# Pacing of the indirect scatter and gather DMAs that the Pool queue issues in the rank and attend stages

A Trainium2 kernel in raw Bass, reviewed for correctness before it was run.

## The reference

~~~python
import numpy as np
import jax
import jax.numpy as jnp
def _softmax(x, axis=-1):
    return jax.nn.softmax(x, axis=axis)
def _gelu(x):
    return jax.nn.gelu(x, approximate=True)
def _silu(x):
    return jax.nn.silu(x)
def _sigmoid(x):
    return jax.nn.sigmoid(x)
def _layernorm(x, axis=-1, eps=1e-05):
    m = jnp.mean(x, axis=axis, keepdims=True)
    v = jnp.var(x, axis=axis, keepdims=True)
    return (x - m) / jnp.sqrt(v + eps)
def _scatter_add(tgt, idx, src, axis=0):
    return tgt.at[idx].add(src)
def _segment_sum(src, seg, n):
    return jax.ops.segment_sum(src, seg, n)
kernel_name = 'mk_gnn_resnorm_d1_gnn_r8_84e603'
def setup_inputs(seed: int=0):
    np.random.seed(seed)
    _w = jnp.asarray
    def _rec_inputs():
        import jax
        import jax.numpy as jnp
        _gk = jax.random.key(seed)
        x = -0.0003713 + 1 * jax.random.normal(jax.random.fold_in(_gk, 1), (6250, 128), jnp.float32)
        _s = jax.random.randint(jax.random.fold_in(_gk, 2), (50000,), 0, 6250, jnp.int32)
        _d = jax.random.randint(jax.random.fold_in(_gk, 3), (50000,), 0, 6250, jnp.int32)
        _loop = jnp.arange(6250, dtype=jnp.int32)
        src = jnp.concatenate([_s, _d, _loop])
        dst = jnp.concatenate([_d, _s, _loop])
        _o = jnp.argsort(dst, stable=True)
        src = src[_o]
        dst = dst[_o]
        edge_attr_128 = 9.41057e-06 + 1 * jax.random.normal(jax.random.fold_in(_gk, 11), (106250, 128), jnp.float32)
        return (x, src, dst, edge_attr_128)
    x, src, dst, edge_attr_128 = _rec_inputs()
    def _L0_gnn_setup():
        import jax, jax.numpy as jnp
        import numpy as np
        HIDDEN = 128
        HEADS = 8
        HEAD_DIM = HIDDEN // HEADS
        N_NODES = 12500
        N_EDGES = 200000
        key = jax.random.key(seed)
        ks = jax.random.split(key, 12)
        s = 1.0 / np.sqrt(HIDDEN)
        inp = {'x': jax.random.normal(ks[0], (N_NODES, HIDDEN), dtype=jnp.float32), 'edge_index': jax.random.randint(ks[1], (2, N_EDGES), 0, N_NODES, dtype=jnp.int32), 'edge_emb': jax.random.normal(ks[2], (N_EDGES, HIDDEN), dtype=jnp.float32), 'q_w': jax.random.uniform(ks[3], (HIDDEN, HIDDEN), jnp.float32, -s, s), 'q_b': jax.random.uniform(ks[4], (HIDDEN,), jnp.float32, -s, s), 'k_w': jax.random.uniform(ks[5], (HIDDEN, HIDDEN), jnp.float32, -s, s), 'k_b': jax.random.uniform(ks[6], (HIDDEN,), jnp.float32, -s, s), 'v_w': jax.random.uniform(ks[7], (HIDDEN, HIDDEN), jnp.float32, -s, s), 'v_b': jax.random.uniform(ks[8], (HIDDEN,), jnp.float32, -s, s), 'out_w': jax.random.uniform(ks[9], (HIDDEN, HIDDEN), jnp.float32, -s, s), 'out_b': jax.random.uniform(ks[10], (HIDDEN,), jnp.float32, -s, s), 'eb_w': jax.random.uniform(ks[11], (HEADS, HIDDEN), jnp.float32, -s, s), 'eb_b': jnp.zeros((HEADS,), dtype=jnp.float32)}
        return inp
    _L0_gnn_all = _L0_gnn_setup()
    _L0_gnn_in = {k: v for k, v in _L0_gnn_all.items() if k in ('q_w', 'q_b', 'k_w', 'k_b', 'v_w', 'v_b', 'out_w', 'out_b', 'eb_w', 'eb_b')}
    del _L0_gnn_all
    return {'x': x, 'src': src, 'dst': dst, 'edge_attr_128': edge_attr_128, 'L0_gnn_q_w': _L0_gnn_in['q_w'], 'L0_gnn_q_b': _L0_gnn_in['q_b'], 'L0_gnn_k_w': _L0_gnn_in['k_w'], 'L0_gnn_k_b': _L0_gnn_in['k_b'], 'L0_gnn_v_w': _L0_gnn_in['v_w'], 'L0_gnn_v_b': _L0_gnn_in['v_b'], 'L0_gnn_out_w': _L0_gnn_in['out_w'], 'L0_gnn_out_b': _L0_gnn_in['out_b'], 'L0_gnn_eb_w': _L0_gnn_in['eb_w'], 'L0_gnn_eb_b': _L0_gnn_in['eb_b']}
def reference(x, src, dst, edge_attr_128, L0_gnn_q_w, L0_gnn_q_b, L0_gnn_k_w, L0_gnn_k_b, L0_gnn_v_w, L0_gnn_v_b, L0_gnn_out_w, L0_gnn_out_b, L0_gnn_eb_w, L0_gnn_eb_b):
    import jax
    import jax.numpy as jnp
    def _L0_gnn_ref(x, edge_index, edge_emb, q_w, q_b, k_w, k_b, v_w, v_b, out_w, out_b, eb_w, eb_b):
        import jax, jax.numpy as jnp
        import numpy as np
        HIDDEN = 128
        HEADS = 8
        HEAD_DIM = HIDDEN // HEADS
        N_NODES = 12500
        N_EDGES = 200000
        n = x.shape[0]
        q = (x @ q_w.T + q_b).reshape(n, HEADS, HEAD_DIM)
        k = (x @ k_w.T + k_b).reshape(n, HEADS, HEAD_DIM)
        v = (x @ v_w.T + v_b).reshape(n, HEADS, HEAD_DIM)
        row, col = (edge_index[0], edge_index[1])
        scores = jnp.einsum('ehd,ehd->eh', q[row], k[col]) / jnp.sqrt(jnp.float32(HEAD_DIM))
        scores = scores + edge_emb @ eb_w.T + eb_b
        seg_max = jax.ops.segment_max(scores, row, num_segments=n)
        exp_scores = jnp.exp(scores - seg_max[row])
        seg_sum = jax.ops.segment_sum(exp_scores, row, num_segments=n)
        attn = exp_scores / (seg_sum[row] + 1e-10)
        weighted_v = attn[..., None] * v[col]
        out = jax.ops.segment_sum(weighted_v, row, num_segments=n)
        out = out.reshape(n, HIDDEN)
        return out @ out_w.T + out_b
    edge_index = jnp.stack([src, dst])
    x = _layernorm(x + _L0_gnn_ref(x, edge_index, edge_attr_128, L0_gnn_q_w, L0_gnn_q_b, L0_gnn_k_w, L0_gnn_k_b, L0_gnn_v_w, L0_gnn_v_b, L0_gnn_out_w, L0_gnn_out_b, L0_gnn_eb_w, L0_gnn_eb_b), axis=-1)
    return x
_drawn_inputs = setup_inputs
def setup_inputs(seed=0):
    import zlib
    import numpy as np
    out = dict(_drawn_inputs(seed))
    spreads = {'L0_gnn_eb_b': (0.0, 0.8)}
    factors = {'L0_gnn_q_b': 8.0, 'L0_gnn_k_b': 8.0}
    for name, (base, spread) in spreads.items():
        noise = np.random.default_rng([zlib.crc32(name.encode()), seed]).standard_normal(out[name].shape)
        drawn = base * np.exp(spread * noise) if base else spread * noise
        out[name] = jnp.asarray(drawn.astype(out[name].dtype))
    for name, factor in factors.items():
        out[name] = (out[name] * factor).astype(out[name].dtype)
    return out
~~~

## The kernel before

This version passed the check below.

Parts that the change does not touch are left out, as marked.

~~~python
from contextlib import ExitStack
import concourse.bass as bass
import concourse.mybir as mybir
P = 128
F32, BF16, I32 = mybir.dt.float32, mybir.dt.bfloat16, mybir.dt.int32
ALU = mybir.AluOpType
ACT = mybir.ActivationFunctionType
AX = mybir.AxisListType
ds = bass.ds
N, D = 6250, 128
E = 106250
H = 8
DH = D // H
EPS = 1e-5
BN = P - 1
B = -(-N // BN)
BC = B + 2
G = 8
EC = E // P
REST = E - EC * P
SI = -(-(EC + 1) // (2 * G)) * 2
CI = SI * G
T = -(-((E + B * (P - 1)) // P) // (2 * G)) * (2 * G)
ST = T // G
ROWS = T * P + G * P
RW = 16
W = H + D
MT = -(-T // P)
MW = H + W
TRASH = B * P + P
BIG = 1.0e30
GH = G * H
FB = 5
# ... lines 34 to 37 left out
def build(nc, x, src, dst, edge, q_w, q_b, k_w, k_b, v_w, v_b, out_w, out_b, eb_w, eb_b, out):
    kv_dram = nc.dram_tensor("kv_rows", [N, 2 * D], F32, kind="Internal").ap()
    rec_dram = nc.dram_tensor("sorted_records", [ROWS, RW], I32, kind="Internal").ap()
    piece_dram = nc.dram_tensor("pieces", [T, W], F32, kind="Internal").ap()
    ends_dram = nc.dram_tensor("segment_ends", [H, T, 4], F32, kind="Internal").ap()
    merge_dram = nc.dram_tensor("merge_rows", [TRASH + MT * P, MW], F32, kind="Internal").ap()
    with ExitStack() as keep:
        sb = lambda name, shape, dt: keep.enter_context(nc.sbuf_tensor(name, shape, dt))
        c = {
# ... lines 47 to 56 left out
            "carrier": keep.enter_context(nc.semaphore("carrier")),
# ... lines 58 to 60 left out
        with ExitStack() as queries:
            q3 = queries.enter_context(nc.sbuf_tensor("q3", [P, B, 3, D], BF16))
            with ExitStack() as ranks:
                rsb = lambda name, shape, dt: ranks.enter_context(nc.sbuf_tensor(name, shape, dt))
# ... lines 65 to 78 left out
def allocators(nc, ctx, stage):
    return (lambda name, shape, dt: ctx.enter_context(nc.sbuf_tensor(f"{stage}_{name}", shape, dt)),
            lambda name, shape, dt: ctx.enter_context(nc.psum_tensor(f"{stage}_{name}", shape, dt)),
            lambda name: ctx.enter_context(nc.semaphore(f"{stage}_{name}")))
# ... lines 83 to 242 left out
def prepare(nc, c, r, q3, cnt, x, kv_dram, rec_dram, merge_dram):
    S = B // FB
    CS = SI // S
# ... lines 246 to 252 left out
    with ExitStack() as ctx:
# ... lines 254 to 286 left out
        def _(pool):
# ... lines 288 to 301 left out
            def step(k, u):
# ... lines 303 to 307 left out
                if not start(k, u):
                    pool.wait_ge(q_part2, s)
                pool.sem_inc(c["carrier"], 1)
                pool.tensor_tensor(q_left[:], q_out[:, u], part(0), ALU.subtract).then_inc(q_rest, 1)
                pool.wait_ge(q_rest, s + 1)
                pool.tensor_copy(part(1), q_left[:]).then_inc(q_part1, 1)
                pool.wait_ge(q_part1, s + 1)
                pool.sem_inc(c["carrier"], 1)
                pool.tensor_tensor(part(2), q_left[:], part(1), ALU.subtract).then_inc(q_part2, 1)
            in_pairs(pool, step, S)
# ... lines 318 to 320 left out
        def _(pe):
# ... lines 322 to 326 left out
            def step(k, u):
# ... lines 328 to 337 left out
                for i, part in enumerate(parts):
                    for w in range(2):
                        count_step(s * CS + 2 * i + w, w)
                    for what, j in part:
# ... lines 342 to 351 left out
                        if j == FB - 1:
                            mm.then_inc(ready, 1)
            pe.sem_inc(hot_used, 1)
            pe.wait_ge(zeroed, 1)
            pe.matmul(cnt_ps[:, 0:BC], zerob[:], zerob[:, 0:BC], start=True, stop=False)
# ... lines 357 to 419 left out
def tables(nc, c, r, cnt):
    with ExitStack() as ctx:
# ... lines 422 to 444 left out
        def _(dve):
# ... lines 446 to 455 left out
            then(dve.tensor_tensor_scan(last[:], onesb[:], tiles[:], 0.0, ALU.mult, ALU.add))
            dve.sem_inc(last_known, 1)
            then(dve.tensor_tensor(tiles[:], last[:], tiles[:], ALU.subtract))
            then(dve.scalar_tensor_tensor(first[:, 0:B], tiles[:], float(P), tot_ps[:, 256:256 + B], ALU.mult, ALU.add))
            then(dve.tensor_copy(r["start_a"][:], first[:]))
            then(dve.tensor_tensor(r["start_r"][:], first[:], r["start_a"][:], ALU.subtract))
            dve.wait_ge(summed, 2)
            then(dve.tensor_copy(lastc[0:B, :], turn_ps[0:B, 0:1]))
            then(dve.tensor_scalar(ended[0:B, :], iota_t[0:B, :], lastc[0:B, 0:1], None, ALU.is_ge))
            dve.sem_inc(step_done, 1)
            dve.wait_ge(summed, 3)
            then(dve.tensor_scalar(c["bucket_of"][:].rearrange("a (k t) -> a k t", k=2), bkt_ps[0:1, :, 0:half],
                                   float(B - 1), None, ALU.min))
        @block.tensor
        def _(pe):
            pe.matmul(tot_ps[:, 0:BC], c["ones"][:], cnt[:], start=True, stop=True)
            pe.matmul(tot_ps[:, 256:256 + BC], c["belowf"][:], cnt[:], start=True, stop=True).then_inc(summed, 1)
            pe.wait_ge(last_known, 1)
            pe.transpose(turn_ps[0:B, 0:P], last[:], c["ident"][:]).then_inc(summed, 1)
            pe.wait_ge(step_done, 1)
            for k in range(2):
                mm = pe.matmul(bkt_ps[0:1, k, 0:half], c["ones"][0:B, 0:1], ended[0:B, k * half:(k + 1) * half],
                               start=True, stop=True)
            mm.then_inc(summed, 1)
def in_fours(eng, step, steps):
    whole = (steps - 4) // 4
    for k in range(2):
        for v in range(4):
            step(k, v)
    with eng.Fori(2, whole) as k:
        for v in range(4):
            step(k, v)
    for s in range(4 * whole, steps):
        step(s // 4, s % 4)
def tile_hots(dve, c, r, hot_lo, hot_hi, s, part):
    at = ds(s * G, G)
    if part == "lo":
        return dve.tensor_tensor(hot_lo, bcast(c["iota_r"][:], 1, G), bcast(r["lo"][:, at], 2, P), ALU.is_equal)
    return dve.tensor_tensor(hot_hi, bcast(c["iota_r"][:, 0:BC], 1, G), bcast(r["hi"][:, at], 2, BC), ALU.is_equal)
def rank(nc, c, r, edge, rec_dram):
    ahead = lambda k, v: (k, v + 1) if v < 3 else (k + 1, 0)
    behind = lambda k, v: (k, v - 1) if v > 0 else (k - 1, 3)
    fixed = lambda k: isinstance(k, int)
    until = lambda k, v, n: fixed(k) and 4 * k + v < n
    last = lambda k, v: fixed(k) and 4 * k + v == SI - 1
    with ExitStack() as ctx:
        sb, psum, sem = allocators(nc, ctx, "rank")
        edges = sb("edges", [P, 2, G, D], F32)
        edges_t = sb("edges_t", [P, 2, G, P], F32)
        hot_lo = sb("hot_lo", [P, 4, G, P], BF16)
        hot_hi = sb("hot_hi", [P, 4, G, BC], BF16)
        hot_lo_t = sb("hot_lo_t", [P, 4, G, P], BF16)
        before = sb("before", [P, 2, G, P], BF16)
        next_a = sb("next_a", [P, 2, G + 1, BC], BF16)
        next_r = sb("next_r", [P, 2, G + 1, BC], BF16)
        bias_t = sb("bias_t", [GH, 2, P], F32)
        picked = sb("picked", [P, G, BC], F32)
        slotf = sb("slotf", [P, G], F32)
        slot = sb("slot", [P, G], I32)
        within = sb("within", [P, G], I32)
        tile8 = sb("tile8", [P, G], I32)
        group = sb("group", [P, G], I32)
        row = sb("row", [P, 4, G], I32)
        record = sb("record", [P, 4, G, RW], I32)
        turn_ps = psum("turn_ps", [P, G, P], BF16)
        edge_ps = psum("edge_ps", [P, 2, 4, P], F32)
        next_ps = psum("next_ps", [P, 512], F32)
        same_ps = psum("same_ps", [P, 2, 4, P], F32)
        slot_ps = psum("slot_ps", [P, 512], F32)
        bias_ps = psum("bias_ps", [P, 512], F32)
        edges_in = [sem(f"edges_in{u}") for u in range(2)]
        scattered = [sem(f"scattered{v}") for v in range(4)]
        bias_t_kept = sem("bias_t_kept")
        edges_turned, edges_kept, bias_ready = map(sem, ("edges_turned", "edges_kept", "bias_ready"))
        hot_ready, lo_turned, lo_kept, same_ready, before_ready = map(
            sem, ("hot_ready", "lo_turned", "lo_kept", "same_ready", "before_ready"))
        next_ready, next_a_kept, next_r_kept, slots_ready = map(
            sem, ("next_ready", "next_a_kept", "next_r_kept", "slots_ready"))
        picked_ready, slotf_ready, slot_ready, bits_ready, joined, rows_ready, meta_kept, table_ready = map(
            sem, ("picked_ready", "slotf_ready", "slot_ready", "bits_ready", "joined", "rows_ready", "meta_kept", "table_ready"))
        block = ctx.enter_context(nc.Block())
        LAST = SI - 1
        tail = EC - LAST * G
        assert 0 < tail < G and SI % 4 == 0 and G * BC + GH <= 512
        in_sixteenths = lambda k, v: 16 * (2 * k + v // 2 + 1) + (16 if last(k, v) else 0)
        @block.sync
        def _(sp):
            by_col = edge[0:EC * P, :].rearrange("(p j) d -> p j d", p=P)
            first = lambda k: isinstance(k, int) and k == 0
            end = lambda k, u: isinstance(k, int) and k == SI // 2 - 1 and u == 1
            def step(k, u):
                if not first(k):
                    sp.wait_ge(edges_turned, 2 * (2 * (k - 1) + u) + 2)
                if end(k, u):
                    sp.dma_start(edges[:, u, 0:tail, :], by_col[:, LAST * G:EC, :]).then_inc(edges_in[u], 16)
                    sp.dma_start(edges[0:REST, u, tail, :], edge[EC * P:E, :]).then_inc(edges_in[u], 16)
                else:
                    sp.dma_start(edges[:, u, :, :], by_col[:, ds((2 * k + u) * G, G), :]).then_inc(edges_in[u], 16)
            in_pairs(sp, step, SI)
        @block.gpsimd
        def _(pool):
            def step(k, v):
                s = 4 * k + v
                pool.wait_ge(rows_ready, s + 1)
                pool.wait_ge(meta_kept, s + 1)
                pool.sem_inc(c["carrier"], 1)
                for t in range(G):
                    pool.indirect_dma_start(rec_dram[:, :], bass.IndirectOffsetOnAxis(ap=row[:, v, t:t + 1], axis=0),
                                            record[:, v, t, :], None).then_inc(scattered[v], 16)
            in_fours(pool, step, SI)
            for v in range(4):
                pool.wait_ge(scattered[v], 16 * G * (SI // 4))
        @block.tensor
        def _(pe):
            def turn_lo(k, v):
                s = 4 * k + v
                pe.wait_ge(hot_ready, s + 1)
                if not until(k, v, 1):
                    pe.wait_ge(lo_kept, s)
                for t in range(G):
                    mm = pe.transpose(turn_ps[:, t, :], hot_lo[:, v, t, :], c["identb"][:])
                mm.then_inc(lo_turned, 1)
            def turn_edges(k, v):
                s, u = 4 * k + v, v % 2
                pe.wait_ge(edges_in[u], in_sixteenths(k, v))
                for q in range(2):
                    if not until(k, v, 1):
                        pe.wait_ge(edges_kept, 2 * s - 1 + q)
                    for t in range(4):
                        mm = pe.transpose(edge_ps[:, q, t, :], edges[:, u, 4 * q + t, :], c["ident"][:])
                    mm.then_inc(edges_turned, 1)
            def count_up(k, v):
                s, u = 4 * k + v, v % 2
                if until(k, v, 1):
                    pe.wait_ge(table_ready, 2)
                else:
                    pe.wait_ge(next_r_kept, s)
                base = lambda part: bcast(part[:, 1 - u, G, :], 1, G + 1)
                table = next_ps[:, 0:(G + 1) * BC].rearrange("p (t b) -> p t b", t=G + 1)
                pe.matmul(table, c["identb"][:], base(next_a), start=True, stop=False)
                pe.matmul(table, c["identb"][:], base(next_r), start=False, stop=False)
                for t in range(G):
                    mm = pe.matmul(table[:, t + 1:, :], hot_lo[:, v, t, :], bcast(hot_hi[:, v, t, :], 1, G - t),
                                   start=False, stop=(t == G - 1))
                mm.then_inc(next_ready, 1)
            def same(k, v):
                s = 4 * k + v
                pe.wait_ge(lo_kept, s + 1)
                for q in range(2):
                    if not until(k, v, 1):
                        pe.wait_ge(before_ready, 2 * s - 1 + q)
                    for t in range(4):
                        mm = pe.matmul(same_ps[:, q, t, :], hot_lo_t[:, v, 4 * q + t, :], hot_lo_t[:, v, 4 * q + t, :],
                                       start=True, stop=True)
                    mm.then_inc(same_ready, 1)
            def biases(k, v):
                s, u = 4 * k + v, v % 2
                pe.wait_ge(edges_kept, 2 * s + 2)
                pe.sem_inc(c["carrier"], 1)
                if not until(k, v, 1):
                    pe.wait_ge(bias_t_kept, s)
                    pe.sem_inc(c["carrier"], 1)
                o = bias_ps[0:GH, 0:P]
                pe.matmul(o, c["b_eb"][:], c["ones"][0:1, :], start=True, stop=False)
                for t in range(G):
                    mm = pe.matmul(o, c["w_eb"][:, t, :], edges_t[:, u, t, :], start=False, stop=(t == G - 1))
                mm.then_inc(bias_ready, 1)
            def slots(k, v):
                s, u = 4 * k + v, v % 2
                pe.wait_ge(before_ready, 2 * s + 2)
                pe.wait_ge(next_r_kept, s + 1)
                if not until(k, v, 1):
                    pe.wait_ge(picked_ready, s)
                for t in range(G):
                    o = slot_ps[:, t * BC:(t + 1) * BC]
                    pe.matmul(o, hot_lo_t[:, v, t, :], next_a[:, u, t, :], start=True, stop=False)
                    pe.matmul(o, hot_lo_t[:, v, t, :], next_r[:, u, t, :], start=False, stop=False)
                    pe.matmul(o, before[:, u, t, :], hot_hi[:, v, t, :], start=False, stop=True)
                pe.wait_ge(bias_t_kept, s + 1)
                pe.sem_inc(c["carrier"], 1)
                pe.transpose(slot_ps[:, G * BC:G * BC + GH], bias_t[:, u, :], c["ident"][0:GH, 0:GH]).then_inc(slots_ready, 1)
            def step(k, v):
                if not last(k, v):
                    turn_lo(*ahead(k, v))
                count_up(k, v)
                same(k, v)
                if not last(k, v):
                    turn_edges(*ahead(k, v))
                biases(k, v)
                if not until(k, v, 1):
                    slots(*behind(k, v))
            turn_lo(0, 0)
            turn_edges(0, 0)
            in_fours(pe, step, SI)
            slots((SI - 1) // 4, (SI - 1) % 4)
        @block.scalar
        def _(act):
            def keep_lo(k, v):
                s = 4 * k + v
                act.wait_ge(lo_turned, s + 1)
                if not until(k, v, 4):
                    act.wait_ge(slots_ready, s - 3)
                act.copy(hot_lo_t[:, v], turn_ps[:]).then_inc(lo_kept, 1)
            def keep_edges(k, v):
                s, u = 4 * k + v, v % 2
                for q in range(2):
                    act.wait_ge(edges_turned, 2 * s + q + 1)
                    if not until(k, v, 2):
                        act.wait_ge(bias_ready, s - 1)
                    act.copy(edges_t[:, u, 4 * q:4 * q + 4, :], edge_ps[:, q]).then_inc(edges_kept, 1)
            def step(k, v):
                s, u = 4 * k + v, v % 2
                if not last(k, v):
# ... lines 669 to 682 left out
        def _(dve):
# ... lines 684 to 700 left out
            def pick(k, v):
                s = 4 * k + v
                dve.wait_ge(slots_ready, s + 1)
                if not until(k, v, 4):
                    dve.wait_ge(scattered[v], 16 * G * k)
                dve.tensor_copy(record[:, v, :, H:H + 3], r["meta"][:, ds(s * G, G), :])
                dve.tensor_copy(record[:, v, :, 0:H].bitcast(F32),
# ... lines 708 to 744 left out
            dve.tensor_copy(next_r[:, 1, G, :], r["start_r"][:]).then_inc(table_ready, 1)
            in_fours(dve, step, SI)
            for s in (SI - 2, SI - 1):
                pick(s // 4, s % 4)
                place(s // 4, s % 4, False)
def buckets(nc, c, engine, s, lo, hi):
    _, values = nc.values_load_multi_w_load_instructions(
        c["bucket_of"][0:1, ds(s * G + lo, hi - lo)], engines=[engine], min_val=0, max_val=B - 1,
        skip_runtime_bounds_check_because="count() bounds them by a min with B - 1")
    return values
def attend(nc, c, q3, acc, kv_dram, rec_dram, piece_dram, ends_dram):
    off = lambda k, v, d: (k + (v + d) // 4, (v + d) % 4)
    fixed = lambda k: isinstance(k, int)
    inside = lambda k, v: not fixed(k) or 0 <= 4 * k + v < ST
    until = lambda k, v, n: fixed(k) and 4 * k + v < n
    used = lambda k, v: 2 * k + v // 2
    banks = [range(0, 3), range(3, 6), range(6, G)]
    NB = len(banks)
    def whole_run(eng, step):
        for s in range(-4, 0):
            step(s // 4, s % 4)
        in_fours(eng, step, ST)
        for s in range(ST, ST + 4):
            step(s // 4, s % 4)
    with ExitStack() as ctx:
        sb, psum, sem = allocators(nc, ctx, "attend")
        rec = sb("rec", [P, 4, G, RW], I32)
        kv = sb("kv", [P, 4, G, 2 * D], F32)
        keyf = sb("keyf", [P, 4, G, H], F32)
        row_b = sb("row_b", [P, 4, G], BF16)
        row_s = sb("row_s", [P, 4, G], BF16)
        key_t = sb("key_t", [GH, 4, P], F32)
        reset = sb("reset", [GH, 2, P + 1], F32)
        begun = sb("begun", [GH, 1], F32)
        carried = sb("carried", [GH, P], F32)
        keep = sb("keep", [P, G], F32)
        row_k = sb("row_k", [P, G], BF16)
        off2 = sb("off2", [P, 2, 4, P], BF16)
        hot_t = sb("hot_t", [P, 2, G, P], BF16)
        hot_b = sb("hot_b", [P, P, G], BF16)
        hot = sb("hot", [P, 2, G, P], F32)
        prod = sb("prod", [P, 2, 4, D], F32)
        score = sb("score", [P, 4, G, H], F32)
        run_max = sb("run_max", [GH, P], F32)
        seg_max = sb("seg_max", [GH, 2, P], F32)
        wv = sb("wv", [P, 4, G, W], F32)
        piece = sb("piece", [1, 2, G, W], F32)
        ends = sb("ends", [GH, 2, 4], F32)
        neg_row = sb("neg_row", [P, 1], F32)
        key_ps = psum("key_ps", [P, 512], F32)
        seg_ps = psum("seg_ps", [P, 512], F32)
        lo_ps = psum("lo_ps", [P, 4, P], F32)
        q_ps = psum("q_ps", [P, 2, 4, P], F32)
        sum_ps = psum("sum_ps", [P, NB, 512], F32)
        rec_in = [sem(f"rec_in{v}") for v in range(4)]
        kv_in = [sem(f"kv_in{v}") for v in range(4)]
        ends_out = [sem(f"ends_out{u}") for u in range(2)]
        pieces_out = [sem(f"pieces_out{u}") for u in range(2)]
        cleared, keys_ready, keys_turned, keys_kept, same_ready, reset_ready, begun_ready = map(
            sem, ("cleared", "keys_ready", "keys_turned", "keys_kept", "same_ready", "reset_ready", "begun_ready"))
        carried_ready, keep_ready, row_ready, hot_b_ready, hot_ready, lo_turned, squared, hot_t_ready = map(
            sem, ("carried_ready", "keep_ready", "row_ready", "hot_b_ready", "hot_ready", "lo_turned",
                  "squared", "hot_t_ready"))
        q_ready, prod_ready, dot_ready, score_ready, turned, run_ready, max_ready, rel_ready = map(
            sem, ("q_ready", "prod_ready", "dot_ready", "score_ready", "turned", "run_ready", "max_ready", "rel_ready"))
        exp_ready, weighted, sums_ready, summed, piece_kept, ends_kept = map(
            sem, ("exp_ready", "weighted", "sums_ready", "summed", "piece_kept", "ends_kept"))
        block = ctx.enter_context(nc.Block())
        @block.sync
        def _(sp):
            def load(k, v):
                s = 4 * k + v
                if not until(k, v, 4):
                    sp.wait_ge(score_ready, s - 3)
                    sp.sem_inc(c["carrier"], 1)
                    sp.wait_ge(kv_in[v], 16 * G * k)
                    sp.sem_inc(c["carrier"], 1)
                sp.dma_start(rec[:, v], rec_dram[ds(s * (G * P), G * P), :].rearrange("(p t) w -> p t w", t=G)
                             ).then_inc(rec_in[v], 16)
            def store_ends(k, v):
                s, u = 4 * k + v, v % 2
                sp.wait_ge(ends_kept, s + 1)
                sp.dma_start(ends_dram[:, ds(s * G, G), :].rearrange("h t w -> t h w"), ends[:, u, :]).then_inc(ends_out[u], 16)
            def store_pieces(k, v):
                s, u = 4 * k + v, v % 2
                sp.wait_ge(piece_kept, NB * (s + 1))
                sp.dma_start(piece_dram[ds(s * G, G), :].rearrange("(a t) w -> a t w", a=1), piece[:, u]
                             ).then_inc(pieces_out[u], 16)
            def step(k, v):
                for d, each in ((4, load), (-1, store_ends), (-4, store_pieces)):
                    if inside(*off(k, v, d)):
                        each(*off(k, v, d))
            whole_run(sp, step)
            for u in range(2):
                sp.wait_ge(pieces_out[u], 16 * (ST // 2))
                sp.wait_ge(ends_out[u], 16 * (ST // 2))
        @block.gpsimd
        def _(pool):
            def step(k, v):
                s = 4 * k + v
                if not until(k, v, 4):
                    pool.wait_ge(weighted, s - 3)
                pool.wait_ge(rec_in[v], 16 * (k + 1))
                pool.sem_inc(c["carrier"], 1)
                for t in range(G):
                    pool.indirect_dma_start(kv[:, v, t, :], None, kv_dram[:, :],
                                            bass.IndirectOffsetOnAxis(ap=rec[:, v, t, H + 2:H + 3], axis=0)
                                            ).then_inc(kv_in[v], 16)
            in_fours(pool, step, ST)
        @block.tensor
        def _(pe):
            def spread_rows(k, v, q):
                s = 4 * k + v
                pe.wait_ge(keys_ready, s + 1)
                if not (until(k, v, 1) and q == 0):
                    pe.wait_ge(squared, 2 * s + q)
                for t in range(4):
                    mm = pe.matmul(lo_ps[:, t, :], row_b[:, v, 4 * q + t:4 * q + t + 1].broadcast_to([P, P]),
                                   c["identb"][:], start=True, stop=True)
                mm.then_inc(lo_turned, 1)
            def q_rows(k, v):
                s, u = 4 * k + v, v % 2
                bucket = buckets(nc, c, mybir.EngineType.PE, s, 0, G)
                for q in range(2):
                    pe.wait_ge(hot_t_ready, 2 * s + q + 1)
                    if not until(k, v, 1):
                        pe.wait_ge(prod_ready, 2 * s - 1 + q)
                    for t in range(4):
                        for part in range(3):
                            mm = pe.matmul(q_ps[:, q, t, :], hot_t[:, u, 4 * q + t, :],
                                           q3[:, ds(bucket[4 * q + t], 1), part, :], start=(part == 0), stop=(part == 2))
                    mm.then_inc(q_ready, 1)
            def turn_scores(k, v):
                s = 4 * k + v
                own, ago = inside(k, v), inside(*off(k, v, -1))
                if own:
                    pe.wait_ge(score_ready, s + 1)
                    pe.sem_inc(c["carrier"], 1)
                if ago:
                    pe.wait_ge(max_ready, s)
                    pe.sem_inc(c["carrier"], 1)
                if own:
                    mm = pe.transpose(seg_ps[0:GH, 0:P], score[:, v].rearrange("p t h -> p (t h)"), c["ident"][:])
                if ago:
                    mm = pe.transpose(seg_ps[:, 192:192 + GH], seg_max[:, 1 - v % 2, :], c["ident"][0:GH, 0:GH])
                mm.then_inc(turned, 1)
            def sums(k, v):
                s, u = 4 * k + v, v % 2
                pe.wait_ge(hot_ready, s + 1)
                pe.sem_inc(c["carrier"], 1)
                pe.wait_ge(weighted, s + 1)
                pe.sem_inc(c["carrier"], 1)
                for bank in range(NB):
                    if not until(k, v, 1):
                        pe.wait_ge(piece_kept, NB * (s - 1) + bank + 1)
                        pe.sem_inc(c["carrier"], 1)
                    for i, t in enumerate(banks[bank]):
                        mm = pe.matmul(sum_ps[:, bank, i * W:(i + 1) * W], hot[:, u, t, :], wv[:, v % 4, t, :],
                                       start=True, stop=True)
                    mm.then_inc(sums_ready, 1)
            def turn_keys(k, v):
                s = 4 * k + v
                more, own, ago = inside(*off(k, v, 1)), inside(k, v), inside(*off(k, v, -1))
                if more:
                    pe.wait_ge(keys_ready, s + 2)
                    pe.sem_inc(c["carrier"], 1)
                if own:
                    pe.wait_ge(keys_kept, s + 1)
                    pe.sem_inc(c["carrier"], 1)
                if ago:
                    pe.wait_ge(carried_ready, s)
                    pe.sem_inc(c["carrier"], 1)
                if more:
                    mm = pe.transpose(key_ps[0:GH, 0:P], keyf[:, (v + 1) % 4].rearrange("p t h -> p (t h)"), c["ident"][:])
                if own:
                    pe.matmul(key_ps[0:GH, P:P + 1], c["shift"][:], key_t[:, v, P - 1:P], start=True, stop=False)
                    mm = pe.matmul(key_ps[0:GH, P:P + 1], c["wrap"][:], key_t[:, (v - 1) % 4, P - 1:P], start=False, stop=True)
                if ago:
                    mm = pe.transpose(key_ps[:, 192:192 + GH], carried[:], c["ident"][0:GH, 0:GH])
                mm.then_inc(keys_turned, 1)
            def step(k, v):
                nxt, third, ago = off(k, v, 1), off(k, v, 3), off(k, v, -3)
                if inside(*nxt):
                    q_rows(*nxt)
                if inside(*third):
                    spread_rows(*third, 0)
                if inside(k, v) or inside(*off(k, v, -1)):
                    turn_scores(k, v)
                if inside(*ago):
                    sums(*ago)
                if inside(*third):
                    spread_rows(*third, 1)
                if inside(*nxt) or inside(k, v) or inside(*off(k, v, -1)):
                    turn_keys(k, v)
            pe.wait_ge(cleared, 1)
            whole_run(pe, step)
        @block.scalar
        def _(act):
            def keys(k, v):
                s = 4 * k + v
                act.wait_ge(rec_in[v], 16 * (k + 1))
                if not until(k, v, 4):
                    act.wait_ge(keys_turned, s - 3)
                    act.wait_ge(lo_turned, 2 * s - 6)
                act.copy(keyf[:, v], rec[:, v, :, H:H + 1].broadcast_to([P, G, H]))
                act.copy(row_b[:, v], rec[:, v, :, H + 1]).then_inc(keys_ready, 1)
            def keep_keys(k, v):
                act.wait_ge(keys_turned, 4 * k + v + 1)
                act.copy(key_t[:, v, :], key_ps[0:GH, 0:P]).then_inc(keys_kept, 1)
            def square(k, v, q):
                s = 4 * k + v
# ... lines 956 to 1018 left out
        def _(dve):
# ... lines 1020 to 1027 left out
            def products(k, v, loads):
                s = 4 * k + v
                bucket = ()
                dve.wait_ge(kv_in[v], 16 * G * (k + 1))
                for q in range(2):
                    dve.wait_ge(q_ready, 2 * s + q + 1)
# ... lines 1034 to 1118 left out
def merge(nc, c, acc, x, x_rows, piece_dram, ends_dram, merge_dram):
    TP = MT * P
    with ExitStack() as ctx:
# ... lines 1122 to 1147 left out
        flags_placed, top_ready, parts_turned, runs_ready = map(sem, ("flags_placed", "top_ready", "parts_turned", "runs_ready"))
        ends_in, piece_in, cleared, done, exp_ready, rows_ready, cols_ready, part_ready, total_ready, total_kept, scattered = map(
            sem, ("ends_in", "piece_in", "cleared", "done", "exp_ready", "rows_ready", "cols_ready",
                  "part_ready", "total_ready", "total_kept", "scattered"))
        rel_ready, x_in, x_cleared, spread, goes_on_ready = map(sem, ("rel_ready", "x_in", "x_cleared", "spread", "goes_on_ready"))
        block = ctx.enter_context(nc.Block())
# ... lines 1154 to 1170 left out
        def _(pool):
# ... lines 1172 to 1183 left out
            for j in range(MT):
                pool.indirect_dma_start(merge_dram[:, :], bass.IndirectOffsetOnAxis(ap=index[:, j:j + 1], axis=0),
                                        total[:, j, :], None).then_inc(scattered, 16)
            pool.wait_ge(scattered, 16 * MT)
        @block.scalar
        def _(act):
# ... lines 1190 to 1220 left out
        def _(dve):
# ... lines 1222 to 1230 left out
            if rest:
                dve.memset(rows[:, 0:2, T:], 0.0)
                dve.memset(rows[:, 3, T:], 0.0)
                then(dve.memset(piece[:, full:MT, :], 0.0))
            dve.sem_inc(cleared, 1)
            dve.wait_ge(ends_in, 16)
            first, last = ends[:, :, 2], ends[:, :, 3]
            dve.tensor_tensor(carry[:, 1:T], ends[:, 1:T, 2], ends[:, 0:T - 1, 3], ALU.is_equal)
            dve.tensor_tensor(rows[:, 3, 1:T], ends[:, 1:T, 2], ends[:, 0:T - 1, 2], ALU.is_equal)
            then(dve.tensor_tensor(whole[:], first, last, ALU.is_equal))
            dve.sem_inc(flags_placed, 1)
            dve.tensor_scalar(reset[:, 0:2 * T:2], carry[:, 0:T], 1.0, BIG, ALU.subtract, ALU.mult)
            dve.tensor_scalar(reset[:, 1:2 * T:2], whole[:], 1.0, BIG, ALU.subtract, ALU.mult)
# ... lines 1244 to 1261 left out
            then(dve.tensor_tensor(rows[:, 1, 1:T], rows[:, 1, 1:T], carry[:, 1:T], ALU.mult))
            dve.sem_inc(rows_ready, 1)
            dve.wait_ge(cols_ready, 1)
            then(dve.tensor_copy(cols[:].rearrange("p m j h -> p (m j h)"), col_ps[:, 0:3 * MT * H]))
# ... lines 1266 to 1279 left out
def finish(nc, c, acc, x_rows, merge_dram, out):
    S = B // FB
# ... lines 1282 to 1288 left out
    with ExitStack() as ctx:
# ... lines 1290 to 1322 left out
        def _(pool):
            def step(k, u):
                s = 2 * k + u
                at = ds(s * FB, FB)
                if not early(k, u):
                    pool.wait_ge(mixed_ready, s - 1)
                    pool.sem_inc(c["carrier"], 1)
                pool.tensor_tensor(by_head(both[:, u]), by_head(acc[:, 0, at, :]), bcast(factor[:, at, :], 2, W // H), ALU.mult
                                   ).then_inc(scaled, 1)
                pool.wait_ge(scaled, s + 1)
                pool.sem_inc(c["carrier"], 1)
                pool.tensor_tensor(both[:, u], both[:, u], add[:, at, H:], ALU.add).then_inc(both_ready, 1)
            for i, (b0, b1) in enumerate(((0, head), (head, B))):
# ... lines 1336 to 1362 left out
        def _(act):
# ... lines 1364 to 1369 left out
            def norm(k, u):
                act.wait_ge(offset_ready, 2 * k + u + 1)
                if not early(k, u):
                    act.wait_ge(y_out[u], 32 * k)
                    act.sem_inc(c["carrier"], 1)
                for j in range(FB):
                    ins = act.activation(y[:, u, j, :], res[:, u, j, :], ACT.Identity, bias=offset[:, j:j + 1], scale=scale[:, j:j + 1])
# ... lines 1377 to 1401 left out
        def _(dve):
# ... lines 1403 to 1425 left out
            def step(k, u):
# ... lines 1427 to 1443 left out
                if not start(k, u):
                    dve.wait_ge(moments_ready, FB * s)
                    dve.sem_inc(c["carrier"], 1)
                for j in range(FB):
                    dve.bn_stats(stats[:, j, :], res[:, u, j, :]).then_inc(stats_ready, 1)
                dve.wait_ge(stats_ready, FB * s + FB)
                dve.sem_inc(c["carrier"], 1)
                for j in range(FB):
                    dve.bn_aggr(moments[:, u, j, :], stats[:, j, :]).then_inc(moments_ready, 1)
# ... lines 1453 to 1459 left out
_INS = ["x", "src", "dst", "edge_attr_128"] + [f"L0_gnn_{m}_{p}" for m in ("q", "k", "v", "out", "eb") for p in "wb"]
def kernel(**inputs):
# ... lines 1462 to 1466 left out
    args = [nc.dram_tensor(name, a.shape, mybir.dt.from_np(a.dtype), kind="ExternalInput").ap() for name, a in arrays.items()]
    out = nc.dram_tensor("out", (N, D), F32, kind="ExternalOutput").ap()
# ... lines 1469 to 1471 left out
~~~

## The change

In `rank` and in `attend`, Pool issues eight indirect DMAs per step, one for each column of a group. The change holds back each DMA from the third onward until the count on the step's own semaphore has risen by one DMA fewer than have been issued. This is meant to keep about two indirect DMAs outstanding, so descriptors do not pile up on the software queue while one transfer still overlaps the next. Each new wait is followed by a `carrier` increment, as elsewhere in the kernel.

~~~diff
--- before.py
+++ after.py
@@ -559,8 +559,11 @@
                 pool.wait_ge(rows_ready, s + 1)
                 pool.wait_ge(meta_kept, s + 1)
                 pool.sem_inc(c["carrier"], 1)
                 for t in range(G):
+                    if t > 1:
+                        pool.wait_ge(scattered[v], 16 * G * k + 16 * (t - 1))
+                        pool.sem_inc(c["carrier"], 1)
                     pool.indirect_dma_start(rec_dram[:, :], bass.IndirectOffsetOnAxis(ap=row[:, v, t:t + 1], axis=0),
                                             record[:, v, t, :], None).then_inc(scattered[v], 16)
             in_fours(pool, step, SI)
             for v in range(4):
@@ -846,8 +849,11 @@
                     pool.wait_ge(weighted, s - 3)
                 pool.wait_ge(rec_in[v], 16 * (k + 1))
                 pool.sem_inc(c["carrier"], 1)
                 for t in range(G):
+                    if t > 1:
+                        pool.wait_ge(kv_in[v], 16 * G * k + 16 * (t - 1))
+                        pool.sem_inc(c["carrier"], 1)
                     pool.indirect_dma_start(kv[:, v, t, :], None, kv_dram[:, :],
                                             bass.IndirectOffsetOnAxis(ap=rec[:, v, t, H + 2:H + 3], axis=0)
                                             ).then_inc(kv_in[v], 16)
             in_fours(pool, step, ST)
~~~

## The check

The check is the build for the chip, then a run in the instruction-level simulator with its race detector on. The run must end, and the outputs must be finite and agree with the reference within bounds. The ways it can end:

A. it passes
B. a data race: two accesses to the same memory (SBUF, PSUM or DRAM) that nothing orders, a PSUM bank conflict among them
C. a semaphore race: a wait that different increments can meet, or an increment or clear that is not ordered with a wait and can change what the wait sees
D. deadlock or hang: instructions wait on each other for ever, whether the build finds the cycle, the simulator stops, or the run times out
E. NaN or inf turns up in an output or on the way
F. wrong values: finite, but they differ from the reference by more than the check allows
G. a read of memory that was never written or still holds another tile's data, or an access out of bounds
H. the build refuses the kernel: no space, an operand or instruction that the hardware rules do not allow, or a check of the builder such as low-precision accumulation
I. the chip stops the program with an error

## The review, before the run

**The new waits: the highest risk.** Each scatter does `.then_inc(scattered[v], 16)`. All eight DMAs of a step use the same semaphore. Before DMA `t`, Pool now runs `pool.wait_ge(scattered[v], 16 * G * k + 16 * (t - 1))`.

Take `rank`, k = 0, v = 0:
- DMAs 0 and 1 are issued with nothing between them.
- At t = 2 the wait asks for 16, while 32 increments are outstanding.
- The intended meaning is that DMA 0 has landed. However, 16 can also be reached by DMA 1 alone, or by some engines' shares of each.

At t = 3 the wait asks for 32. DMA 0 or DMA 1 may still be unfinished, because the wait at t = 2 did not establish which had completed, and 48 increments are possible. The pattern repeats up to t = 7, which asks for 96 with 112 issued.

Common issue from Pool does not settle this. The Trainium skill's DMA page (DMA: Bandwidth & Descriptors) says 16 engines finish independently and each adds its own 1. It warns that a wait on a semaphore shared by two in-flight DMAs can pass before the earlier one has landed. It asks for one semaphore per in-flight slot.

The attend gather has the same form on `kv_in[v]`.

**Earlier waits.** The visible DMA waits ask for everything issued so far on their semaphore:
- DVE waits `scattered[v], 16 * G * k` before `record[:, v]` is rewritten. Pool issues the next batch only after `rows_ready`.
- `products` waits `16 * G * (k + 1)`, and the next gathers wait on `weighted`.
- The sync queue's `kv_in[v], 16 * G * k` comes before the `rec_in[v]` load that Pool needs for the next batch.
- `edges_in`'s final wait covers both last DMAs.

The separate semaphores for each `u` or `v` keep these counts exact. The new waits are the visible DMA waits that ask for fewer increments than have been issued. Waiting for `16 * t` before DMA `t` would be exact with one in flight; a depth of two needs two semaphores.

**Data ordering.** No buffer relies on the new partial waits. `record` and `row` reuse, and `kv` and `rec` reuse, still depend on full batch counts. Wrong values are therefore unlikely even if a wait passes early. The exposure is the semaphore check itself.

**Counts over all trips.**
- SI = 104, so each `scattered[v]` ends at 16·8·26 = 3328. The final wait asks for exactly that.
- T = 880 and ST = 110. `kv_in[0]` and `kv_in[1]` see 28 batches; `kv_in[2]` and `kv_in[3]` see 27.
- The base `16 * G * k` is right in the static trips, the `Fori` trips and the tail.
- Earlier batches have completed before the base is used: through `scattered` → `pick` → `rows_ready` in `rank`, and through `kv_in` → `products` → `weighted` in `attend`.

**Deadlock.** Each new threshold is at most the total already issued by Pool. Those DMAs need nothing that Pool issues later. Safe.

**Build.** The threshold is an affine expression in `k`, like existing waits. Each new wait has a `carrier` increment between it and the DMA. No tile, bank or shape changes. PE loops already hold many such register-valued waits.

**Numerics, initialisation and bounds.** Offsets, sources and destinations are unchanged. Slower issue cannot change a value.

**Least trusted place.** `pool.wait_ge(scattered[v], 16 * G * k + 16 * (t - 1))` at t = 2 in the first `rank` step is the earliest new wait. It passes only if the detector treats DMA completions on the Pool queue as ordered. Nothing in the code provides that order, and the per-slot semaphores elsewhere suggest it is not assumed.

Chances: A 23%, B 3%, C 68%, D 2%, E 0.5%, F 1%, G 0.5%, H 1.5%, I 0.5%.

Forecast: C.

## The result

The version failed with a semaphore race.

~~~text
SemaphoreRace: Pool (I-1893) waits for semaphore $143 rank_scattered0 >= 16, which can be met by Pool (I-1888) (incremented it to 16) and also by Pool (I-1891) (incremented it to 32): on hardware the wait may pass after either.
~~~

## The repair

A later version passed the same check. Against the failing version:

~~~diff
--- before.py
+++ after.py
@@ -554,20 +554,20 @@
             in_pairs(sp, step, SI)
         @block.gpsimd
         def _(pool):
             def step(k, v):
                 s = 4 * k + v
                 pool.wait_ge(rows_ready, s + 1)
                 pool.wait_ge(meta_kept, s + 1)
                 pool.sem_inc(c["carrier"], 1)
                 for t in range(G):
-                    if t > 1:
-                        pool.wait_ge(scattered[v], 16 * G * k + 16 * (t - 1))
+                    if t == G // 2:
+                        pool.wait_ge(scattered[v], 16 * G * k + 16 * t)
                         pool.sem_inc(c["carrier"], 1)
                     pool.indirect_dma_start(rec_dram[:, :], bass.IndirectOffsetOnAxis(ap=row[:, v, t:t + 1], axis=0),
                                             record[:, v, t, :], None).then_inc(scattered[v], 16)
             in_fours(pool, step, SI)
             for v in range(4):
                 pool.wait_ge(scattered[v], 16 * G * (SI // 4))
         @block.tensor
         def _(pe):
             def turn_lo(k, v):
@@ -844,20 +844,20 @@
         @block.gpsimd
         def _(pool):
             def step(k, v):
                 s = 4 * k + v
                 if not until(k, v, 4):
                     pool.wait_ge(weighted, s - 3)
                 pool.wait_ge(rec_in[v], 16 * (k + 1))
                 pool.sem_inc(c["carrier"], 1)
                 for t in range(G):
-                    if t > 1:
-                        pool.wait_ge(kv_in[v], 16 * G * k + 16 * (t - 1))
+                    if t == G // 2:
+                        pool.wait_ge(kv_in[v], 16 * G * k + 16 * t)
                         pool.sem_inc(c["carrier"], 1)
                     pool.indirect_dma_start(kv[:, v, t, :], None, kv_dram[:, :],
                                             bass.IndirectOffsetOnAxis(ap=rec[:, v, t, H + 2:H + 3], axis=0)
                                             ).then_inc(kv_in[v], 16)
             in_fours(pool, step, ST)
         @block.tensor
         def _(pe):
             def spread_rows(k, v, q):
                 s = 4 * k + v
~~~

## Which parts matter

Each of these was run through the same check:

- only the part of the repair at lines 563 to 564 (from `if t > 1:`) of the failing version: failed with a semaphore race ("SemaphoreRace: Pool (I-4940) waits for semaphore $172 attend_kv_in0 >= 16, which can be met by Pool (I-4935) (incremented it to 16) and also by Pool (I-4938) (incremented it to 32): on hardware the wait may pass after either.")
- only the part of the repair at lines 853 to 854 (from `if t > 1:`) of the failing version: failed with a semaphore race, as before

## Why

**The lines.** Two waits cause it:
- In `rank`: `pool.wait_ge(scattered[v], 16 * G * k + 16 * (t - 1))`.
- In `attend`: `pool.wait_ge(kv_in[v], 16 * G * k + 16 * (t - 1))`.

Both stand under `if t > 1:`. All eight indirect DMAs of a step increment one semaphore by 16 each.

**How the message arises.** The reported threshold is 16 on `rank_scattered0`. With v = 0, `16 * 8 * k + 16 * (t - 1) = 16` holds only for k = 0, t = 2. This is therefore the first new wait of the first step.
- Pool issues DMA 0 and DMA 1 with no wait between them.
- In the simulator's run the first increment took the semaphore to 16 and the second took it to 32.
- The wait needs 16, and either DMA's increments can supply it. Nothing says which DMA ends first.

That is the message: the wait "can be met by Pool (I-1888) (incremented it to 16) and also by Pool (I-1891) (incremented it to 32)". At every later `t` the threshold is again 16 below what has been issued. The result's message names this wait, and no message shown reports the later ones separately.

**The repair.** The condition becomes `if t == G // 2:` and the threshold `16 * G * k + 16 * t`. At t = 4 the step has issued DMAs 0 to 3. The wait asks for 64 above the step's base, which is everything issued on that semaphore so far. No increment above that count can arrive while the wait is pending, because Pool issues DMA 4 only after it.

The two changed lines work together. The threshold `16 * t` makes the count exact, and the condition picks the one `t` at which to wait. This cures the fault and does not merely silence the check: when the wait passes, all four DMAs have landed, whatever their order. The price is that Pool drains four DMAs mid-step instead of sliding with about two outstanding.

**What the part runs decide.** The two stages hold independent copies of the fault.
- With only the `rank` part repaired, the run failed in `attend` on `attend_kv_in0 >= 16`. That is again k = 0, t = 2, v = 0.
- With only the `attend` part repaired, the `rank` wait failed as before.

Both parts are needed.

**What has no part in it.** `pool.sem_inc(c["carrier"], 1)` after the wait is the same before and after the repair. The base `16 * G * k` is also unchanged, so it was not at fault.

**Not settled.** A wait for `16 * G * k + 16 * t` before every DMA from t = 1 should also be exact, with one DMA of the step in flight. So should alternating two semaphores by the parity of `t`, with the full-count waits adjusted. Neither was run. It is also not shown whether any pacing was needed, since the kernel without it passed.

## On a chip

By the Trainium skill's DMA page (DMA: Bandwidth & Descriptors) the ambiguity is real: 16 engines finish independently, and a count shared by two in-flight DMAs can be filled before the earlier one has landed. In the printed code the reuse of `record` and `kv` rests on full-batch waits, so the likely harm is loose pacing rather than wrong values. Parts of the kernel are left out and no chip run is shown.

## The review in hindsight

The review was right and named the exact wait the tool reported: t = 2 in the first `rank` step, with its twin in `attend`. The deciding step was to count issued increments against the threshold: "At t = 2 the wait asks for 16, while 32 increments are outstanding." It then declined to treat issue from one engine as completion order. It also checked that the older visible waits ask for everything issued, which fits the kernel's pass before the change, though some of its waits are not printed.

One small gap lies in the suggested remedy. The review offered only one DMA in flight, or two semaphores for a depth of two. The repair shows a third way on a single semaphore: issue several DMAs, then wait for their full sum before issuing more.

## What to carry to other kernels

When a change adds throttling between DMAs that share a semaphore, compare each threshold with the total that any engine may have issued on it by the time the wait passes. A wait for less than that total can be met by different DMAs when they were issued with no wait between them, even when one engine issued them all in order. It is enough that each wait asks for the full count issued so far and that nothing beyond that count is issued on that semaphore until it passes; to wait for one DMA while others stay in flight, look for one semaphore per in-flight slot. When the same pattern is copied into several stages, repair every copy: each one here failed alone.
